# Image and text token mixing followed by top-two mixture of experts

A Trainium2 kernel in raw Bass, and a series of changes to it. Each change is traced through the code, then its result is given.

A first block turns image patches and text into token rows, applies attention and a windowed nine-tap mixing step, chooses two experts per token, and scatters the rows into `xslots` by expert slot. Vector's `tile_list` then works out, in columns of `prod[0]` and `prod[1]`, which expert, start row and wait bound belongs to each of up to 92 tiles. A second block loops over these tiles: Sync loads and transposes rows, Tensor multiplies by the expert weights, Scalar and Vector form the gated products, and the pool queue adds the result rows into `out` by indirect DMA. Semaphores order everything: Vector's own chain counts `step` through `done` and `after`, and the adds of even and odd tiles count in `added[0]` and `added[1]`. `tile_first` tells the pool how many earlier tiles' adds must have landed before a tile's own adds start.

## The inputs

The reference program's inputs, by name, type and shape:

~~~text
x: float32 [32, 3, 224, 224]
txt: float32 [32, 77, 192]
L0_tok_W: float32 [192, 3, 16, 16]
L0_tok_b: float32 [192]
L0_attn_dw_w: float32 [192, 1, 9]
L0_attn_pw_w: float32 [12, 16, 16]
L0_attn_pw_b: float32 [192]
L0_attn_ak_w: float32 [12, 9, 16]
L0_attn_ak_b: float32 [108]
L0_attn_pt_w: float32 [192, 192]
L0_attn_pt_b: float32 [192]
L0_ffn_Wg: float32 [192, 8]
L0_ffn_W1: float32 [8, 192, 1024]
L0_ffn_W2: float32 [8, 512, 192]
~~~

## The kernel

This version passes the check below. Parts that the changes do not touch are left out, as marked.

~~~python
import numpy as np
import concourse.bass as bass
from concourse import mybir
from contextlib import ExitStack
B, CIN, IMG, PATCH = 32, 3, 224, 16
GRID = IMG // PATCH
CURVE = 16
TI, TT, D = CURVE * CURVE, 77, 192
L = TI + TT
KC = CIN * PATCH * PATCH // 128
H, IPG, K = 12, 16, 9
PAD = (K - 1) // 2
D2 = D - 128
HA = 128 // IPG
HB = H - HA
E, TOPK, HID = 8, 2, 512
CAP = int(1.2 * B * L / E)
CHUNK = 128
TS = 256
NCH = TS // CHUNK
TPE = -(-TOPK * CAP // TS)
CAPE = TPE * TS
NS = E * CAPE
FILL_ROWS, DUMMY = 5, 1280
N = B * L
BODY, HALF = 8, 3
UNITS = max(2 * k + min((E - k) * -(-TOPK * CAP // CHUNK), (TOPK * N + (E - k) * (CHUNK - 1)) // CHUNK) for k in range(E))
NHALF = UNITS % 2 + E
NT = (UNITS - NHALF + 1) // 2 + NHALF
NBODY = -(-NT // BODY)
NSTEP = 2 * TPE - 2
EPS = 1e-5
ROOT = D ** 0.5
NPAIR = B // 2
CT = [128, 128, TT]
ROW = 2 * D + H * K
SEG, R = 32, 11
LROWS = SEG * R + 2 * PAD
GIMG = 128 // SEG
NG = B // GIMG
FULL, RL = L // R, L % R
SLICES = [(0, 6), (6, R)]
NSL = len(SLICES)
WIDE = max(b - a for a, b in SLICES)
PAIRS = [min(2 * n, R - 2) for n in range(-(-R // 2))]
AFTER = sum(r + 2 <= SLICES[0][1] for r in PAIRS)
BIG = 1e30
LOB, LOA, META = D, D + D2, 2 * D
XW = META + 8
WSCALE = 64.0
F1, NJ = 2 * HID, HID // 128
EARLY, MIDDLE = 3, 5
WROW = 2 * F1 + NJ * D
def build(nc, x, txt, wpatch, tokb, dw, pw, pwb, akA, akB, akb, ptA, ptB, ptb, wg, wgpair, W1, W2,
          ident, lower, revrank, valid, slotbase, tokid, tiling, out):
    fp32, fp16, i32, u16 = mybir.dt.float32, mybir.dt.float16, mybir.dt.int32, mybir.dt.uint16
    ALU, ACT, AX = mybir.AluOpType, mybir.ActivationFunctionType, mybir.AxisListType
    rows = nc.dram_tensor("token_rows", (B, LROWS, ROW), fp32, kind="Internal").ap()
    xslots = nc.dram_tensor("expert_inputs", (NS + TS, XW), u16, kind="Internal").ap()
    begun = nc.dram_tensor("adds_begun", (2, BODY), i32, kind="Internal").ap()
    def wait(eng, sem, value):
        if isinstance(value, int) and value <= 0:
            return
        eng.wait_ge(sem, value)
    def settled(eng):
        eng.sem_inc(passed, 1)
    top = ExitStack()
    with top:
        def allocator(stack):
            return (lambda n, s, dt=fp32: stack.enter_context(nc.sbuf_tensor(n, s, dt)),
                    lambda n, dt=fp32: stack.enter_context(nc.psum_tensor(n, [128, 2048 // (4 if dt == fp32 else 2)], dt)),
                    lambda n: stack.enter_context(nc.semaphore(n)))
# ... lines 73 to 84 left out
        def raw_at(e):
            return w_all[:, e, :, :].rearrange("p s f -> p (s f)").bitcast(fp32)
# ... lines 87 to 93 left out
        def split_high(act, e, raw):
            if e >= EARLY:
                act.wait_ge(w_low, e - 1)
            nc.scalar.mul(w_all[:, e, 0, :], raw, WSCALE).then_inc(w_high, 1)
# ... lines 98 to 105 left out
        def in_slab(name, shape):
            size = 4 * int(np.prod(shape[1:]))
            at = slab[0]
            slab[0] += -(-size // 32) * 32
            assert slab[0] <= slab_end
            return nc.alloc_sbuf_tensor_at(name, shape, fp32, offset=at)
        def scatter_rows(g, n, done):
            k, r = n // R, n % R
            nc.gpsimd.indirect_dma_start(
                out=xslots[:, :], out_offset=bass.IndirectOffsetOnAxis(ap=idx[g % 2][:, k, r:r + 1], axis=0),
                in_=xrow[g % 2][:, r, :], in_offset=None, bounds_check=NS + TS - 1, oob_is_err=False).then_inc(done, 16)
        st = ExitStack()
        with st:
# ... lines 119 to 134 left out
            TILE_AT = [0, 2 * 128, 128]
# ... lines 136 to 149 left out
            krec = sb("krec", [128, R * H])
            prod = [sb(f"prod{n}", [128, WIDE * D]) for n in range(2)]
            zeros = kb[0][:, :, :].rearrange("p a k -> p (a k)")[:, 0:ROW]
            EMPTY = FILL_ROWS * XW // 2
            raw0 = vx[(NG - 2) % 2][:, 0:WROW]
            empty = [prod[v][:, 0:EMPTY].bitcast(u16).rearrange("p (j f) -> p j f", f=XW) for v in range(2)]
            stats2 = sb("stats2", [128, R, 6])
            mv2 = sb("mean_var2", [128, R, 2])
# ... lines 158 to 160 left out
            wgA, wgP, wgC = sb("wgA", [128, E]), sb("wgP", [128, 2 * E]), sb("wgC", [128, E])
            low_sb, ones = sb("lower_sb", [128, 128]), sb("ones", [128, max(128, TOPK * E * R)])
            rev, val, tid = sb("rev", [128, R * E]), sb("val", [128, R]), sb("token_numbers", [128, R])
            sbase = sb("sbase", [128, TOPK * E])
            NB = NBODY * BODY
            tl = sb("tiling", [128, 4 * NB + NSTEP + BODY + NHALF])
            fulls = sb("full_tiles", [128, 3, E + 1])
            lg, lg2, eq = sb("lg", [128, R, E]), sb("lg2", [128, R, E]), sb("eq", [128, R, E])
# ... lines 169 to 171 left out
            inc = sb("running_count", [128, TOPK * E * R])
            cnt, off, base = sb("cnt", [128, 16]), sb("off", [128, 16]), sb("base", [128, 16])
            pos, pos2 = sb("pos", [128, TOPK * E, R]), sb("pos2", [128, TOPK * E, R])
            merged = sb("merged", [128, E, R])
# ... lines 176 to 185 left out
            LG, CN = 256, 448
# ... lines 187 to 228 left out
            CONSTS = [(idn[:, :], ident), (wp_sb[:, :, :], wpatch), (tokb_sb[:, :], tokb), (dw_sb[:, :, :], dw),
# ... lines 230 to 233 left out
            NFIRST = 3
            NCONST = 16 * (len(CONSTS) - NFIRST)
            FILLS = 3
            NFILL = 2 * FILLS
            NQ = len(PAIRS)
            NLN = 4
            LCOLS = [min(512, SLICES[0][1] * D - b * 512) for b in range(len(bankL))]
            STORES = [GIMG + int(lo < RL) for lo, _ in SLICES]
            NSC = TOPK * R
            SC_AT = (0, 7, TOPK * R)
            def loads(g, n):
                return 16 * n * GIMG * (g // 2 + 1)
            def last(p):
                return p == NPAIR - 1
            @block.sync
            def _(sp):
                def load_x(p):
                    sp.dma_start(xb[p % 2][:, :, :], x[2 * p:2 * p + 2, :, :].rearrange("b p f -> p b f"))\
                      .then_inc(x_loaded[p % 2], 16)
                def load_txt(p):
                    u = p % 2
                    wait(sp, row_stored[u], 64 * (p // 2))
                    sp.dma_start(rowb[u][0:TT, 2, :, D:2 * D], txt[2 * p:2 * p + 2, :, :].rearrange("b t d -> t b d"))\
                      .then_inc(txt_loaded[u], 16)
# ... lines 258 to 344 left out
                for s in range(NSL):
                    sp.wait_ge(h_stored[s], 16 * STORES[s] * NG)
            @block.gpsimd
            def _(pool):
                for k, c in enumerate((-0.5, EPS, -1.0, ROOT)):
                    nc.gpsimd.memset(cst[:, k, :], c).then_inc(cst_set, 1)
                pool.wait_ge(cst_set, 4)
                pool.wait_ge(zeroed, 1)
                for v in range(2):
                    nc.gpsimd.iota(prod[v][:, 0:EMPTY].bitcast(i32).rearrange("p (j f) -> p j f", f=XW // 2)
                                   [:, :, META // 2:META // 2 + 1],
                                   [[1, FILL_ROWS]], base=N + v * CHUNK * FILL_ROWS,
                                   channel_multiplier=FILL_ROWS).then_inc(empty_set, 1)
                def layer_norm(mean, var, tmp, res, n, done, at, back=2):
                    TTn = nc.gpsimd.tensor_tensor
                    TTn(tmp[:, 0, :], var, cst[:, 1, 0:n], ALU.add).then_inc(done, 1)
                    pool.wait_ge(done, at + 1)
                    TTn(res[:, 0, :], tmp[:, 0, :], cst[:, 0, 0:n], ALU.pow).then_inc(done, 1)
                    pool.wait_ge(done, at + 2)
                    TTn(tmp[:, 1, :], mean, res[:, 0, :], ALU.mult).then_inc(done, 1)
                    pool.wait_ge(done, at + 3)
                    TTn(res[:, 1, :], tmp[:, 1, :], cst[:, back, 0:n], ALU.mult).then_inc(done, 1)
                def pair_norm(p):
                    pool.wait_ge(var_done, p + 1)
                    wait(pool, qn_ready, p)
                    layer_norm(mean[:, :], var[:, :], tmp6, rs, 6, ln_step, NLN * p, back=3)
                def slice_norm(g, s):
                    ss, n = slice(*SLICES[s]), NSL * g + s
                    pool.wait_ge(aggr2_done, n + 1)
                    wait(pool, xn_ready, n + 1 - NSL)
                    layer_norm(mv2[:, ss, 0], mv2[:, ss, 1], tmp2[:, :, ss], rs2[:, :, ss], SLICES[s][1] - SLICES[s][0],
                               ln2_step, NLN * n)
                def low_parts(g, s):
                    ss, x16 = slice(*SLICES[s]), xrow16[g % 2]
                    pool.wait_ge(xh_ready, NSL * g + s + 1)
                    nc.gpsimd.tensor_tensor(x16[:, ss, LOB:LOA], xn[:, ss, 128:D], x16[:, ss, 128:D], ALU.subtract)
                    nc.gpsimd.tensor_tensor(x16[:, ss, LOA:META], xn[:, ss, 0:128], x16[:, ss, 0:128], ALU.subtract)\
                        .then_inc(xl_ready, 1)
                def scatter(g, half):
                    if half == 0:
                        pool.wait_ge(idx_ready, g + 1)
                        pool.wait_ge(xl_ready, NSL * g + NSL)
                        if g == 0:
                            pool.wait_ge(fill_done, 16 * NFILL)
                        settled(pool)
                    for n in range(SC_AT[half], SC_AT[half + 1]):
                        scatter_rows(g, n, scattered)
                    if half:
                        pool.wait_ge(scattered, 16 * NSC * (g + 1))
                        pool.sem_inc(rows_sent, 1)
                pair_norm(0)
                for it in range(NG):
# ... lines 397 to 421 left out
                low_parts(NG - 1, 1)
                pool.wait_ge(idx_ready, NG)
                pool.wait_ge(xl_ready, NSL * NG)
                for r in range(R):
                    scatter_rows(NG - 1, r, last_sent)
            @block.scalar
            def _(act):
# ... lines 429 to 440 left out
                def fill(q):
                    for v in range(2):
                        dst = tiles[q, v]
                        act.dma_start(dst, empty[v].rearrange("p j f -> p (j f)").unsqueeze(1).to_broadcast(list(dst.shape)))\
                           .then_inc(fill_done, 16)
# ... lines 446 to 452 left out
                    def spare(n):
                        return qn[u][:, n // 2, n % 2 * D:(n % 2 + 1) * D]
# ... lines 455 to 467 left out
                def all_of(steps):
                    for _ in steps:
                        pass
# ... lines 471 to 489 left out
                def scores_out(p):
                    u = p % 2
                    for c in range(3):
# ... lines 493 to 495 left out
                        T = CT[c]
# ... lines 497 to 510 left out
                def high_parts(g, s):
                    act.wait_ge(xn_ready, NSL * g + s + 1)
                    if s == 0:
                        wait(act, rows_sent, g - 1)
                    ss = slice(*SLICES[s])
                    nc.scalar.copy(xrow16[g % 2][:, ss, 0:D], xn[:, ss, :]).then_inc(xh_ready, 1)
# ... lines 517 to 526 left out
                def exponentials(g):
                    act.wait_ge(sc_ready, g + 1)
                    nc.scalar.activation(kb[g % 2][:, :, :], kb[g % 2][:, :, :], ACT.Exp).then_inc(sc_exp, 1)
                def gate_exponential(g):
                    act.wait_ge(gap_ready, g + 1)
                    nc.scalar.activation(ex[:, :], gap[:, :], ACT.Exp).then_inc(ex_ready, 1)
# ... lines 533 to 597 left out
            def _(dve):
                V = nc.vector
# ... lines 600 to 607 left out
                V.memset(ones[:, :], 1.0)
                V.memset(base[:, :], 0.0)
                V.memset(zeros, 0.0).then_inc(zeroed, 1)
                def patches_out(p):
# ... lines 612 to 619 left out
                def attend(p, t):
# ... lines 621 to 626 left out
                    T = CT[t]
# ... lines 628 to 633 left out
                def done(ins):
                    ins.then_inc(step, 1)
                    counted[0] += 1
                    return counted[0]
                def after(k):
                    dve.wait_ge(step, k)
                def softmax_top(g):
# ... lines 641 to 644 left out
                    after(a)
                    a = done(V.tensor_reduce(kmax[:, :], own[:, :, :], AX.X, ALU.max))
                    after(a)
                    V.tensor_tensor(own[:, :, :], own[:, :, :], kmax[:, :].unsqueeze(2).to_broadcast([128, R * H, K]),
# ... lines 649 to 665 left out
                def window(g, s):
# ... lines 667 to 669 left out
                    def mult(k):
                        if k >= 2:
                            after(added[k - 2])
                        made[k] = done(tap(g, s, k, prod[k % 2]))
                    def add(k):
                        after(max(made[k], added.get(k - 1, 0)))
                        added[k] = done(V.tensor_tensor(acc, acc, prod[k % 2][:, 0:(hi - lo) * D], ALU.add))
                    mult(0)
                    yield
# ... lines 679 to 700 left out
                def top_two(g):
# ... lines 702 to 707 left out
                    for k in range(TOPK):
                        after(a)
                        a = done(V.tensor_reduce(m12[:, k, :], src[:, :, :], AX.X, ALU.max))
                        after(a)
                        a = done(V.tensor_tensor(eq[:, :, :], src[:, :, :],
# ... lines 713 to 715 left out
                        after(a)
                        a = done(V.tensor_reduce(i12[:, k, :], eq[:, :, :], AX.X, ALU.max))
                        after(a)
                        ohk = oh[:, k * E:(k + 1) * E, :].rearrange("p e r -> p r e")
# ... lines 720 to 733 left out
                def offsets(g):
                    dve.wait_ge(pre_ready, g + 1)
                    done(V.tensor_tensor(off[:, :], bankN[:, CN:CN + 16], base[:, :], ALU.add))
                    a = done(V.tensor_tensor(base[:, :], base[:, :], bankN[:, CN + 16:CN + 32], ALU.add))
                    after(a)
                    dve.sem_inc(pre_read, 1)
                def places(g):
# ... lines 741 to 749 left out
                    a = done(V.tensor_tensor(pos[:, :, :], inc[:, :].rearrange("p (a r) -> p a r", r=R),
                                             off[:, :].unsqueeze(2).to_broadcast([128, 16, R]), ALU.add))
                    after(a)
                    a = done(V.tensor_tensor(pos2[:, :, :], pos[:, :, :], ohv[:, :, :], ALU.mult))
                    m = done(V.scalar_tensor_tensor(merged[:, :, :], pos[:, E:2 * E, :], float(CAP),
                                                    sbase[:, 0:E].unsqueeze(2).to_broadcast([128, E, R]),
                                                    ALU.min, ALU.add))
                    after(a)
                    a = done(V.tensor_reduce(posk[:, :, :], pos2[:, :, :].rearrange("p (k e) r -> p k r e", e=E), AX.X, ALU.add))
                    after(m)
                    m = done(V.scalar_tensor_tensor(merged[:, :, :], pos[:, 0:E, :], float(CAP), merged[:, :, :],
                                                    ALU.min, ALU.add))
                    after(max(a, m))
                    a = done(V.tensor_tensor(pos2[:, :, :].rearrange("p (k e) r -> p k e r", e=E),
                                             ohv[:, :, :].rearrange("p (k e) r -> p k e r", e=E),
                                             merged[:, :, :].unsqueeze(1).to_broadcast([128, TOPK, E, R]), ALU.mult))
                    after(a)
                    a = done(V.tensor_reduce(slotk[:, :, :], pos2[:, :, :].rearrange("p (k e) r -> p k r e", e=E), AX.X,
                                             ALU.add))
                    k = done(V.tensor_scalar(keep[:, :, :], posk[:, :, :], float(CAP), None, ALU.is_le))
                    after(k)
                    k = done(V.tensor_tensor(keep[:, :, :], keep[:, :, :],
                                             val[:, :].unsqueeze(1).to_broadcast([128, TOPK, R]), ALU.mult))
                    after(max(a, k))
                    a = done(V.scalar_tensor_tensor(slotk[:, :, :], slotk[:, :, :], -float(NS + TS), keep[:, :, :],
                                                    ALU.add, ALU.mult))
                    wait(dve, rows_sent, g - 1)
                    after(max(b, c))
                    V.scalar_tensor_tensor(row32[:, :, 0:1], w12[:, 0, :].unsqueeze(2), WSCALE ** -2, ex[:, :].unsqueeze(2),
                                           ALU.mult, ALU.mult)
                    V.tensor_tensor(row32[:, :, 1:2], w12[:, 0, :].unsqueeze(2), w12[:, 1, :].unsqueeze(2), ALU.mult)
                    V.tensor_copy(row32[:, :, 2:3], i12[:, 0, :].unsqueeze(2))
                    V.tensor_copy(xrow[g % 2][:, :, :].bitcast(i32)[:, :, META // 2:META // 2 + 1], tid[:, :].unsqueeze(2))
                    after(a)
                    V.tensor_scalar(idx[g % 2][:, :, :], slotk[:, :, :], float(NS + TS), None, ALU.add).then_inc(idx_ready, 1)
                    done(V.tensor_scalar(tid[:, :], tid[:, :], float(GIMG * L), None, ALU.add))
                def tile_list():
                    count = off[:, 0:E]
                    numbers, ahead, least, unused = (tl[:, n * NB:(n + 1) * NB] for n in range(4))
                    steps = tl[:, 4 * NB:4 * NB + NSTEP]
                    places8 = tl[:, 4 * NB + NSTEP:4 * NB + NSTEP + BODY]
                    half_numbers = tl[:, 4 * NB + NSTEP + BODY:]
                    over = prod[0][:, 0:E * NSTEP].rearrange("p (e m) -> p e m", e=E)
                    gone = prod[1][:, 0:NB * E].rearrange("p (n e) -> p n e", e=E)
                    expert, first, row, part_ = (prod[0][:, n * NB:(n + 1) * NB] for n in range(4))
                    units, halves, half_ends, rise = (prod[0][:, 5 * NB + n * E:5 * NB + (n + 1) * E] for n in range(4))
                    half_row = prod[0][:, 5 * NB + 4 * E:5 * NB + 4 * E + NHALF]
                    made, ends, own = (fulls[:, n, :] for n in range(3))
                    def at_halves(table):
                        return table.rearrange("p (i t) -> p i t", t=BODY)[:, 1:1 + NHALF, HALF]
                    gone_half = prod[1][:, NB * E:NB * E + NHALF * E].rearrange("p (n e) -> p n e", e=E)
                    a = done(V.tensor_scalar(base[:, :], base[:, :], float(CAP), None, ALU.min))
                    after(a)
                    a = done(V.tensor_tensor(count, base[:, 0:E], base[:, E:2 * E], ALU.add))
                    after(a)
                    a = done(V.tensor_tensor(over, count.unsqueeze(2).to_broadcast([128, E, NSTEP]),
                                             steps.unsqueeze(1).to_broadcast([128, E, NSTEP]), ALU.is_gt))
                    after(a)
                    a = done(V.tensor_reduce(made[:, 0:E], over.rearrange("p e (m two) -> p e m two", two=2)[:, :, :, 1],
                                             AX.X, ALU.add))
                    b = done(V.tensor_reduce(cnt[:, 0:E], over, AX.X, ALU.add))
                    after(a)
                    a = done(V.tensor_scalar(made[:, 0:E], made[:, 0:E], 1.0, None, ALU.add))
                    after(b)
                    b = done(V.tensor_scalar(units, cnt[:, 0:E], 2.0, None, ALU.add))
                    after(a)
                    a = done(V.tensor_tensor_scan(ends[:, 1:E + 1], ones[:, 0:E], made[:, 0:E], 0.0, ALU.mult, ALU.add))
                    after(a)
                    a = done(V.tensor_scalar(ends, ends, float(NT - NHALF), None, ALU.min))
                    after(a)
                    a = done(V.tensor_tensor(own[:, 0:E], ends[:, 1:E + 1], ends[:, 0:E], ALU.subtract))
                    c = done(V.tensor_tensor(gone, numbers.unsqueeze(2).to_broadcast([128, NB, E]),
                                             ends[:, 1:E + 1].unsqueeze(1).to_broadcast([128, NB, E]), ALU.is_ge))
                    after(max(a, b))
                    a = done(V.scalar_tensor_tensor(halves, own[:, 0:E], -2.0, units, ALU.mult, ALU.add))
                    b = done(V.tensor_tensor(rise, own[:, 1:E + 1], own[:, 0:E], ALU.subtract))
                    after(max(a, b))
                    a = done(V.tensor_tensor_scan(half_ends, ones[:, 0:E], halves, 0.0, ALU.mult, ALU.add))
                    b = done(V.scalar_tensor_tensor(rise, rise, 2.0, halves, ALU.mult, ALU.subtract))
                    after(max(a, b))
                    a = done(V.tensor_tensor(gone_half, half_numbers.unsqueeze(2).to_broadcast([128, NHALF, E]),
                                             half_ends.unsqueeze(1).to_broadcast([128, NHALF, E]), ALU.is_ge))
                    b = done(V.tensor_scalar(rise, rise, float(2 * TPE), None, ALU.add))
                    after(c)
                    d = done(V.tensor_reduce(expert, gone, AX.X, ALU.add))
                    after(max(b, d))
                    r = done(V.scalar_tensor_tensor(row, expert, float(TPE), numbers, ALU.mult, ALU.add))
                    d = done(V.tensor_tensor(gone, gone, own[:, 0:E].unsqueeze(1).to_broadcast([128, NB, E]), ALU.mult))
                    b = done(V.tensor_scalar(rise[:, E - 1:E], rise[:, E - 1:E], float(NS), None, ALU.add))
                    after(max(d, r))
                    d = done(V.tensor_reduce(first, gone, AX.X, ALU.add))
                    c = done(V.tensor_reduce(at_halves(expert), gone_half, AX.X, ALU.add))
                    after(max(b, c, d))
                    a = done(V.tensor_tensor(gone_half, gone_half, rise.unsqueeze(1).to_broadcast([128, NHALF, E]), ALU.mult))
                    r = done(V.tensor_tensor(row, row, first, ALU.subtract))
                    b = done(V.tensor_tensor(first, first, ahead, ALU.add))
                    c = done(V.tensor_scalar(tile_rank[:, :], expert, -1.0, float(E), ALU.mult, ALU.add))
                    d = done(V.tensor_scalar(part_, expert, float(E - 1), None, ALU.min))
                    after(max(a, b, d))
                    a = done(V.tensor_reduce(half_row, gone_half, AX.X, ALU.add))
                    b = done(V.tensor_tensor(first, first, least, ALU.max))
                    grouped = part_.rearrange("p (i t) -> p i t", t=BODY)
                    d = done(V.tensor_tensor(grouped, grouped, places8.unsqueeze(1).to_broadcast([128, NBODY, BODY]), ALU.mult))
                    after(max(a, b, r))
                    a = done(V.tensor_tensor(half_row, half_row, half_numbers, ALU.add))
                    r = done(V.tensor_scalar(row, row, float(TS), float(NS), ALU.mult, ALU.min))
                    b = done(V.tensor_tensor(tile_first[:, :], first, unused, ALU.min))
                    after(max(a, d))
                    a = done(V.scalar_tensor_tensor(half_row, own[:, 0:1].to_broadcast([128, NHALF]), 2.0, half_row,
                                                    ALU.mult, ALU.add))
                    d = done(V.tensor_reduce(expert[:, 0:NBODY], grouped, AX.X, ALU.add))
                    after(max(a, r))
                    a = done(V.tensor_scalar(at_halves(row), half_row, float(CHUNK), float(NS), ALU.mult, ALU.min))
                    after(max(a, d))
                    a = done(V.tensor_copy(tile_row[:, :], row))
                    d = done(V.tensor_copy(tile_experts[:, :], expert[:, 0:NBODY]))
                    after(max(a, b, c, d))
                dve.wait_ge(first_loaded, 16 * NFIRST)
                patches_out(0)
                dve.wait_ge(const_loaded, NCONST)
                for t in range(2):
                    for k in range(K):
                        ins = V.tensor_scalar(conv_w[:, t, k, :], pw_sb[:, t, :], dw_sb[:, t, k:k + 1], None, ALU.mult)
                ins.then_inc(conv_w_ready, 1)
                weighted = [0]
                def windows():
                    for g in range(NG - 1):
                        while weighted[0] <= g:
                            yield False
                        if g == 0:
                            dve.wait_ge(fill_done, 16 * NFILL)
                        for s in range(NSL):
                            for _ in window(g, s):
                                yield True
                            slice_stats(g, s)
                            yield True
                sums = windows()
                def part(n):
                    while n and next(sums, False):
                        n -= 1
                patches_out(1)
                for it in range(NG):
                    p, g, h = 2 * it, it - 1, it - 2
                    attend(p, 0)
                    if it:
# ... lines 895 to 956 left out
            def _(pe):
                T_ = nc.tensor
# ... lines 959 to 969 left out
                def transposes(p):
                    u = p % 2
                    pe.wait_ge(qn_ready, p + 1)
                    for t in range(3):
                        wait(pe, qT_done, 3 * p + t - 1)
                        for c in range(3):
                            T = CT[c]
# ... lines 977 to 1101 left out
        with st:
            sb, pb, sem = allocator(st)
            NX, NY, NMETA, SPARE = 4, 2, 4, 16
            wstage = [sb(f"wstage{n}", [128, WROW]) for n in range(2)]
            slot_meta = [sb(f"slot_meta{n}", [CHUNK, NCH, XW - META], u16) for n in range(NX)]
            meta = [sb(f"meta{n}", [CHUNK, NCH, 1], i32) for n in range(NMETA)]
            unread = sb("unread_rows", [SPARE, 1], i32)
            unread_set = sem("unread_set")
            mine = sb("weight_difference", [CHUNK, NCH, 1])
            wsl = [sb(f"slot_weight{n}", [CHUNK, NCH, 1]) for n in range(NMETA)]
# ... lines 1112 to 1128 left out
            LASTB = NT // BODY
            ADD = 16 * NCH
            def loop(eng, body):
                body(0, BODY)
                with eng.Fori(1, NHALF + 1) as i:
                    body(i, BODY)
                for i in range(NHALF + 1, LASTB):
                    body(i, BODY)
                return body(LASTB, NT - BODY * LASTB)
            def chunks(i, t):
                return NCH // 2 if t == HALF and not isinstance(i, int) else NCH
            SPLIT_AT = {1: MIDDLE, 3: E - 2, 5: E - 1}
            def first_body(i):
                return isinstance(i, int) and i == 0
            def adds(v, i, t):
                return 16 + ADD * (BODY // NY * i + (t + NY - 1 - v) // NY)
            def raw_of(e):
                return wstage[e - E + 2][:, :] if e >= E - 2 else raw_at(e + 2)
            def one(table, i, t):
                return table[0:1, bass.ds(BODY * i + t, 1)]
            @block.sync
            def _(sp):
                def body(i, tiles):
                    for t in range(tiles):
                        n, b = BODY * i + t, t % NX
                        row = sp.value_load(one(tile_row, i, t), min_val=0, max_val=NS)
                        if isinstance(i, int) and i == 0 and t == 0:
                            sp.wait_ge(last_sent, 16 * TOPK * R)
                        wait(sp, up_ready, NJ * (n - NX + 1))
                        settled(sp)
                        nch = chunks(i, t)
                        tile = xslots[bass.ds(row, nch * CHUNK), :]
                        sp.dma_start(xT[b][:, 0:3 * nch * CHUNK].rearrange("p (q s) -> p q s", q=3),
                                     tile[:, 0:META].bitcast(fp16), transpose=True).then_inc(xT_loaded[b], 16)
                        wait(sp, meta_done, n - NX + 1)
                        sp.dma_start(slot_meta[b][:, 0:nch, :], tile[:, META:XW].rearrange("(j p) f -> p j f", p=CHUNK))\
                          .then_inc(meta_loaded[b], 16)
                        if first_body(i) and t < 2:
                            load_w(sp, E - 2 + t, raw_of(E - 2 + t), w_loaded[2 + t])
                loop(sp, body)
            @block.gpsimd
            def _(pool):
                for n in range(R, TOPK * R):
                    scatter_rows(NG - 1, n, last_sent)
                nc.gpsimd.iota(unread[:, :], [[1, 1]], base=N, channel_multiplier=1).then_inc(unread_set, 1)
                pool.wait_ge(unread_set, 1)
                for v in range(NY):
                    pool.dma_start(begun[v:v + 1, :], tile_first[0:1, 0:BODY]).then_inc(added[v], 16)
                def body(i, tiles):
                    for t in range(tiles):
                        n, v = BODY * i + t, t % NY
                        first = pool.value_load(one(tile_first, i, t), min_val=0, max_val=NT)
                        pool.wait_ge(y_evac, n + 1)
                        for v2 in range(NY):
                            pool.wait_ge(added[v2], 16 + ADD * ((first + NY - 1 - v2) // NY))
                        settled(pool)
                        for c in range(NCH):
                            real = c < chunks(i, t)
                            to = meta[t % NMETA][:, c, 0:1] if real else unread[:, 0:1]
                            nc.gpsimd.indirect_dma_start(
                                out=out[:, :], out_offset=bass.IndirectOffsetOnAxis(ap=to, axis=0),
                                in_=yb[v][:, c, :] if real else yb[v][0:SPARE, 0, :], in_offset=None,
                                compute_op=ALU.add).then_inc(added[v], 16)
                loop(pool, body)
                for v in range(NY):
                    pool.wait_ge(added[v], adds(v, 0, NT))
            @block.scalar
            def _(act):
                def body(i, tiles):
                    for t in range(tiles):
                        n, v, s = BODY * i + t, t % 2, chunks(i, t) * CHUNK
                        if first_body(i) and t in SPLIT_AT:
                            e = SPLIT_AT[t]
                            if e >= E - 2:
                                act.wait_ge(w_loaded[e - E + 4], 64)
                            split_high(act, e, raw_of(e))
                        def high(j):
                            act.wait_ge(prod_done, NJ * n + j + 1)
                            if j == 0:
                                wait(act, y_ready, n - 1)
                            nc.scalar.copy(hh[v][:, j, 0:s], hf[j % 2][:, 0:s]).then_inc(hi_done, 1)
                        for j in range(NJ):
                            act.wait_ge(gate_ready, NJ * n + j + 1)
                            wait(act, prod_done, NJ * n + j - 1)
                            nc.scalar.activation(sg[j % 2][:, 0:s], bankG[j % 2][:, 0:s], ACT.Silu,
                                                 scale=1 / WSCALE).then_inc(silu_done, 1)
                            if j:
                                high(j - 1)
                        high(NJ - 1)
                loop(act, body)
            @block.vector
            def _(dve):
                V = nc.vector
                def evac_y(i, t):
                    n, v = BODY * i + t, t % 2
                    wait(dve, added[t % NY], adds(t % NY, i, t - NY + 1))
                    dve.wait_ge(y_ready, n + 1)
                    for c in range(chunks(i, t)):
                        last = V.tensor_scalar(yb[t % NY][:, c, :], bankY[v][:, c * D:(c + 1) * D],
                                               wsl[t % NMETA][:, c, :], None, ALU.mult)
                    last.then_inc(y_evac, 1)
                def body(i, tiles):
                    for t in range(tiles):
                        n, v, b, nch = BODY * i + t, t % 2, t % NX, chunks(i, t)
                        s = nch * CHUNK
                        dve.wait_ge(meta_loaded[b], 16 * (BODY // NX * i + t // NX + 1))
                        before = t - NMETA
                        wait(dve, added[before % NY], adds(before % NY, i, before + 1))
                        word = slot_meta[b][:, 0:nch, :].bitcast(fp32)
                        V.tensor_copy(meta[t % NMETA][:, 0:nch, :], slot_meta[b][:, 0:nch, :].bitcast(i32)[:, :, 0:1])
                        wait(dve, meta_done, n)
                        V.scalar_tensor_tensor(mine[:, 0:nch, :], word[:, :, 3:4], tile_rank[:, bass.ds(n, 1)], word[:, :, 2:3],
                                               ALU.is_equal, ALU.mult).then_inc(mine_done, 1)
                        def low(j):
                            dve.wait_ge(hi_done, NJ * n + j + 1)
                            V.tensor_tensor(hl[v][:, j, 0:s], hf[j % 2][:, 0:s], hh[v][:, j, 0:s], ALU.subtract)\
                                .then_inc(lo_done, 1)
                        for j in range(NJ):
                            dve.wait_ge(silu_done, NJ * n + j + 1)
                            dve.wait_ge(up_ready, NJ * n + j + 1)
                            wait(dve, lo_done, NJ * n + j - 1)
                            V.tensor_tensor(hf[j % 2][:, 0:s], sg[j % 2][:, 0:s], bankU[j][:, 0:s], ALU.mult)\
                                .then_inc(prod_done, 1)
                            if j:
                                low(j - 1)
                            else:
                                dve.wait_ge(mine_done, n + 1)
                                V.tensor_tensor(wsl[t % NMETA][:, 0:nch, :], mine[:, 0:nch, :], word[:, :, 1:2], ALU.add)\
                                    .then_inc(meta_done, 1)
                        low(NJ - 1)
                        if t or not first_body(i):
                            evac_y(i, t - 1)
                        if first_body(i) and t + 1 in SPLIT_AT:
                            split_low(dve, SPLIT_AT[t + 1], raw_of(SPLIT_AT[t + 1]))
                loop(dve, body)
                evac_y(LASTB, NT - BODY * LASTB - 1)
            @block.tensor
            def _(pe):
                T_ = nc.tensor
                def up(i, t, at):
                    n, b, s = BODY * i + t, t % NX, chunks(i, t) * CHUNK
                    if first_body(i):
                        pe.wait_ge(w_low, max(MIDDLE, t + 1))
                    def w(part, lo):
                        return w_flat[:, bass.ds(at + part * WROW + lo, 128)]
                    pe.wait_ge(xT_loaded[b], 16 * (BODY // NX * i + t // NX + 1))
                    high, both, low = (xT[b][:, q * s:(q + 1) * s] for q in range(3))
                    for j in range(NJ):
                        for half, o, ready in ((1, bankG[j % 2][:, 0:s], gate_ready), (0, bankU[j][:, 0:s], up_ready)):
                            if half:
                                wait(pe, silu_done, NJ * n + j - 1)
                            else:
                                wait(pe, prod_done, NJ * (n - 1) + j + 1)
                            lo = half * HID + j * 128
                            T_.matmul(o, w(0, lo), high, start=True, stop=False)
                            T_.matmul(o, w(0, lo), low, start=False, stop=False)
                            T_.matmul(o, w(1, lo), high, start=False, stop=False)
                            T_.matmul(o, w(0, F1 + lo), both, start=False, stop=False)
                            T_.matmul(o, w(1, F1 + lo), both, start=False, stop=True).then_inc(ready, 1)
                def down(i, t, at):
                    n, v = BODY * i + t, t % 2
                    def w(part, j):
                        return w_flat[:, bass.ds(at + part * WROW + 2 * F1 + j * D, D)]
                    pe.wait_ge(lo_done, NJ * n + NJ)
                    wait(pe, y_evac, n - 1)
                    for c in range(chunks(i, t)):
                        cs = slice(c * CHUNK, (c + 1) * CHUNK)
                        o = bankY[v][:, c * D:(c + 1) * D]
                        for j in range(NJ):
                            T_.matmul(o, hh[v][:, j, cs], w(0, j), start=(j == 0), stop=False)
                            T_.matmul(o, hh[v][:, j, cs], w(1, j), start=False, stop=False)
                            mm = T_.matmul(o, hl[v][:, j, cs], w(0, j), start=False, stop=(j == NJ - 1))
                    mm.then_inc(y_ready, 1)
                def weights_of(experts, t):
                    return pe.snap(((experts >> (3 * t)) & (E - 1)) * (2 * WROW), min_val=0, max_val=(E - 1) * 2 * WROW)
                def body(i, tiles):
                    experts = pe.value_load(tile_experts[0:1, bass.ds(i, 1)], min_val=0, max_val=E ** BODY - 1)
                    before = None
                    if not first_body(i):
                        earlier = pe.value_load(tile_experts[0:1, bass.ds(i - 1, 1)], min_val=0, max_val=E ** BODY - 1)
                        before = weights_of(earlier, BODY - 1)
                    for t in range(tiles):
                        at = weights_of(experts, t)
                        up(i, t, at)
                        if before is not None:
                            down(i, t - 1, before)
                        before = at
                    return before
                down(LASTB, NT - BODY * LASTB - 1, loop(pe, body))
# ... lines 1318 to 1331 left out
def _layout(a):
# ... lines 1333 to 1354 left out
    def rep(v, n=1):
        return np.broadcast_to(np.tile(np.asarray(v), n), (128, n * len(v)))
# ... lines 1357 to 1360 left out
    revrank = np.broadcast_to(np.tile(E - np.arange(E), R), (128, R * E)).astype(f)
# ... lines 1362 to 1366 left out
    ahead = np.cumsum(half) - half
    least = np.where(half, nth, np.maximum.accumulate(np.where(half, nth + 1, 0)))
    tiling = np.concatenate([np.where(half, -1, nth - ahead), np.where(half, 0, ahead), least, nth,
                             CHUNK * np.arange(2, 2 * TPE), E ** np.arange(BODY), np.arange(NHALF)])
    return {
        "x": xs, "txt": np.asarray(a["txt"]), "wpatch": wt, "tokb": rep(a["L0_tok_b"], 2), "dw": dwl, "pw": pwl,
# ... lines 1373 to 1378 left out
def kernel(**inputs):
# ... lines 1380 to 1383 left out
    for name, a in _layout(inputs).items():
        a = np.ascontiguousarray(a)
        arrays[f"in_{name}"] = a
        args[name] = nc.dram_tensor(f"in_{name}", a.shape, mybir.dt.from_np(a.dtype), kind="ExternalInput").ap()
    args["out"] = nc.dram_tensor("out_0", (N + DUMMY, D), mybir.dt.float32, kind="ExternalOutput").ap()
# ... lines 1389 to 1392 left out
~~~

## The check

Each version is built for the chip and then run in the instruction-level simulator with its race detector on. The run must end, and the outputs must be finite and agree with the reference within bounds. A version can fail by a data race (a PSUM bank conflict among them), a semaphore race, a deadlock, NaN or inf, wrong values, a read of memory that it has not written, or a refusal by the build. The simulator fills memory that was never written with NaN and refuses most reads of bytes that still belong to an earlier tile.

## Change 1, to the kernel above

~~~diff
--- before.py
+++ after.py
@@ -791,7 +791,7 @@
                     half_numbers = tl[:, 4 * NB + NSTEP + BODY:]
                     over = prod[0][:, 0:E * NSTEP].rearrange("p (e m) -> p e m", e=E)
                     gone = prod[1][:, 0:NB * E].rearrange("p (n e) -> p n e", e=E)
-                    expert, first, row, part_ = (prod[0][:, n * NB:(n + 1) * NB] for n in range(4))
+                    expert, first, row, part_, idle = (prod[0][:, n * NB:(n + 1) * NB] for n in range(5))
                     units, halves, half_ends, rise = (prod[0][:, 5 * NB + n * E:5 * NB + (n + 1) * E] for n in range(4))
                     half_row = prod[0][:, 5 * NB + 4 * E:5 * NB + 4 * E + NHALF]
                     made, ends, own = (fulls[:, n, :] for n in range(3))
@@ -843,11 +843,12 @@
                     a = done(V.tensor_tensor(gone_half, gone_half, rise.unsqueeze(1).to_broadcast([128, NHALF, E]), ALU.mult))
                     r = done(V.tensor_tensor(row, row, first, ALU.subtract))
                     b = done(V.tensor_tensor(first, first, ahead, ALU.add))
+                    e = done(V.tensor_tensor(idle, idle, least, ALU.max))
                     c = done(V.tensor_scalar(tile_rank[:, :], expert, -1.0, float(E), ALU.mult, ALU.add))
                     d = done(V.tensor_scalar(part_, expert, float(E - 1), None, ALU.min))
-                    after(max(a, b, d))
+                    after(max(a, b, d, e))
                     a = done(V.tensor_reduce(half_row, gone_half, AX.X, ALU.add))
-                    b = done(V.tensor_tensor(first, first, least, ALU.max))
+                    b = done(V.tensor_tensor(first, first, idle, ALU.max))
                     grouped = part_.rearrange("p (i t) -> p i t", t=BODY)
                     d = done(V.tensor_tensor(grouped, grouped, places8.unsqueeze(1).to_broadcast([128, NBODY, BODY]), ALU.mult))
                     after(max(a, b, r))
~~~

The change names columns 4*NB to 5*NB of prod[0] as idle, takes the maximum of idle and least in place, and uses idle instead of least in the maximum on first. Two things are to be checked: whether the columns of idle hold written, settled data when the first maximum reads them, and whether tile_first still gives every tile a correct bound on the adds it waits for.

NB is 96, so idle is columns 384 to 480 of `prod[0]`, between part_ (288 to 384) and units (from 480). In `window`, `mult(k)` issues `tap(g, s, k, prod[k % 2])` and `add(k)` reads `prod[k % 2][:, 0:(hi - lo) * D]`, which is 1152 or 960 columns, so the even taps leave finite products there. These steps pass through `done`, and `after(max(b, c, d))` in tile_list waits for a later count of step on Vector's in-order queue. The first maximum reads written, settled data, and `after(max(a, b, d, e))` settles its result before `first` takes it.

A maximum with leftover products keeps `first` at least as large as its old value and as least. `V.tensor_tensor(tile_first[:, :], first, unused, ALU.min)` then caps it at nth, the tile's own number. With that bound at most n, the pool's waits for `16 + ADD * ((first + NY - 1 - v2) // NY)` count only tiles below n, whose adds the pool issued earlier. A raised bound waits longer and loses no ordering.

Verdict: it passes the check.

Result: the version passed the check.

## Change 2, on top of change 1

~~~diff
--- before.py
+++ after.py
@@ -832,7 +832,8 @@
                     b = done(V.tensor_scalar(rise, rise, float(2 * TPE), None, ALU.add))
                     after(c)
                     d = done(V.tensor_reduce(expert, gone, AX.X, ALU.add))
-                    after(max(b, d))
+                    c = done(V.tensor_tensor(idle, gone[:, :, E - 1], unused, ALU.mult))
+                    after(max(b, c, d))
                     r = done(V.scalar_tensor_tensor(row, expert, float(TPE), numbers, ALU.mult, ALU.add))
                     d = done(V.tensor_tensor(gone, gone, own[:, 0:E].unsqueeze(1).to_broadcast([128, NB, E]), ALU.mult))
                     b = done(V.tensor_scalar(rise[:, E - 1:E], rise[:, E - 1:E], float(NS), None, ALU.add))
~~~

The change writes idle as the product of the last expert column of gone and unused, and includes that instruction in the next wait. Two things are to be checked: whether gone[:, :, E - 1] holds its settled comparison results throughout the read for idle, and whether tile_first, with idle taken into its maximum, names for each tile only adds that can finish before that tile's own.

The `ALU.is_ge` comparison with numbers writes gone into columns 0 to 768 of `prod[1]`, and `after(c)` stands between it and both the reduction into expert and the new product. The product then takes over the name c, and `after(max(b, c, d))` waits for it before `V.tensor_tensor(gone, gone, own[:, 0:E]...` overwrites gone. gone_half starts at column 768, so its comparison leaves gone alone. The column is settled from the first read to the last.

gone[:, :, E - 1] is 1 where a tile's number has reached the last end, so idle is nth there and 0 elsewhere. The maximum with least, then with `first`, changes the bound only for those tiles, and the minimum with unused keeps it at nth. For tile 91 with bound 91 the pool waits for 16 + 32 * 46 on `added[0]` and 16 + 32 * 45 on `added[1]`: tiles 0 to 90, all issued before it. Among the adds, evacuating a tile waits only for those up to two tiles back, so no wait ahead of the tile's own adds depends on them.

Verdict: it passes the check.

Result: the version passed the check.

## Change 3, on top of change 2

~~~diff
--- before.py
+++ after.py
@@ -834,13 +834,13 @@
                     d = done(V.tensor_reduce(expert, gone, AX.X, ALU.add))
                     c = done(V.tensor_tensor(idle, gone[:, :, E - 1], unused, ALU.mult))
                     after(max(b, c, d))
-                    r = done(V.scalar_tensor_tensor(row, expert, float(TPE), numbers, ALU.mult, ALU.add))
                     d = done(V.tensor_tensor(gone, gone, own[:, 0:E].unsqueeze(1).to_broadcast([128, NB, E]), ALU.mult))
                     b = done(V.tensor_scalar(rise[:, E - 1:E], rise[:, E - 1:E], float(NS), None, ALU.add))
-                    after(max(d, r))
+                    after(d)
                     d = done(V.tensor_reduce(first, gone, AX.X, ALU.add))
                     c = done(V.tensor_reduce(at_halves(expert), gone_half, AX.X, ALU.add))
-                    after(max(b, c, d))
+                    r = done(V.scalar_tensor_tensor(row, expert, float(TPE), numbers, ALU.mult, ALU.add))
+                    after(max(b, c, d, r))
                     a = done(V.tensor_tensor(gone_half, gone_half, rise.unsqueeze(1).to_broadcast([128, NHALF, E]), ALU.mult))
                     r = done(V.tensor_tensor(row, row, first, ALU.subtract))
                     b = done(V.tensor_tensor(first, first, ahead, ALU.add))
~~~

The change moves the instruction that makes row from expert below the two reductions into first and at_halves(expert), and adjusts the waits around it. Two things are to be checked: whether every column of expert that this instruction reads is settled when it is read, and whether each column of row ends with the right value after half_row is written into at_halves(row).

`c = done(V.tensor_reduce(at_halves(expert), gone_half, AX.X, ALU.add))` writes nine columns of expert in `prod[0]`, and the next instruction, r, reads all 96. The wait above them is `after(d)`, where d counts the product on gone. Three later instructions lie outside that count: the addition to rise, the reduction into `first`, and this reduction into at_halves(expert). `after(max(b, c, d, r))` comes only behind r. The Trainium skill's page "VectorE: DVE Perf Modes" states that the drain between two Vector ops does not make a same-engine read after write safe. The read of those nine columns is unordered against their write, which is a data race.

The other 87 columns of expert were settled by the earlier `after(max(b, c, d))`. In row, the nine affected columns are later overwritten by `V.tensor_scalar(at_halves(row), half_row, float(CHUNK), float(NS), ALU.mult, ALU.min)`, before `tile_row` is copied. Either value would be discarded there, so the results would not change, but the read is still unordered and the race detector rejects the run.

Verdict: it fails with a data race.

Result: the version failed with a data race.

~~~text
RaceCondition: Single-core race (core 0)
READ(prod0) without proper synchronization with prior op WRITE(prod0) which is DVE instruction #1012, but this READ is only synchronized with DVE instructions through #1009.
Prior Instruction I-4377 : DVE TensorReduce out=[dt.float32@prod0_set+11:[[1152, 128], [8, 9]]] in=[dt.float32@prod1_set+768:[[1152, 128], [8, 9], [1, 8]]] op=AluOpType.add axis=AxisListType.X  update:S[vector_step]++1
[cut]
~~~

## Change 4, to the kernel above

~~~diff
--- before.py
+++ after.py
@@ -1170,8 +1170,6 @@
             def _(pool):
                 for n in range(R, TOPK * R):
                     scatter_rows(NG - 1, n, last_sent)
-                nc.gpsimd.iota(unread[:, :], [[1, 1]], base=N, channel_multiplier=1).then_inc(unread_set, 1)
-                pool.wait_ge(unread_set, 1)
                 for v in range(NY):
                     pool.dma_start(begun[v:v + 1, :], tile_first[0:1, 0:BODY]).then_inc(added[v], 16)
                 def body(i, tiles):
~~~

The change removes the iota that writes unread from the pool's second block, together with the wait on unread_set that follows it. Two things are to be checked: whether no remaining wait depends on an increment of unread_set, and whether unread holds valid spare row numbers whenever indirect_dma_start takes its offsets from it.

`pool.wait_ge(unread_set, 1)` was the pool's wait for the iota's single increment, and the two lines leave together. The pool goes from its scatters straight to the DMAs into begun, with no wait on a count that stays at 0. That place holds.

`sb("unread_rows", [SPARE, 1], i32)` takes 16 int32 words under the second `with st:`, from space that the first `with st:` gave back, and taking them writes nothing. The iota with `base=N` put 10656 to 10671 there, rows of out beyond the N tokens. `body(0, BODY)` has an integer i, so chunks gives 2 and its tiles take both offsets from meta. Inside `eng.Fori(1, NHALF + 1)` chunks gives 1 at t equal to HALF. At i = 1, t = 3, for c = 1, real is false and to is `unread[:, 0:1]`. indirect_dma_start then reads offsets from bytes that still belong to an earlier tile, and the read is refused. On a chip, leftover bits would choose the rows of out that receive the adds.

Verdict: it reads memory that it has not written, or goes out of bounds.

Result: the version read memory that it had not written, or went out of bounds.

~~~text
RuntimeError: Attempt to read data for sbuf tensor unread_rows (id: 102) accessed memory that's potentially conflicting with
  - window_values1 (line 70, 
~~~
